# A change to a kernel

A Trainium2 kernel in raw Bass. Each change is traced through the code before it is run; then its result is given, and at the end why.

## The inputs

From the reference program:

~~~python
kernel_name = 'mk_gnn_ffn_d1_gnn_r16_8a17b1'
~~~

The reference program's inputs, by name, type and shape:

~~~text
x: float32 [6250, 256]
src: int32 [100000]
dst: int32 [100000]
L0_gnn_W_in: float32 [256, 256]
L0_gnn_b_in: float32 [256]
L0_gnn_Wl: float32 [4, 256, 256]
L0_gnn_bl: float32 [4, 256]
L0_gnn_Wg: float32 [4, 256, 256]
L0_gnn_bg: float32 [4, 256]
L0_gnn_gamma: float32 [4, 256]
L0_gnn_beta: float32 [4, 256]
L0_ffn_Wr: float32 [256, 8]
L0_ffn_br: float32 [8]
L0_ffn_W1: float32 [8, 256, 512]
L0_ffn_b1: float32 [8, 512]
L0_ffn_W2: float32 [8, 512, 256]
L0_ffn_b2: float32 [8, 256]
L0_ffn_gamma: float32 [256]
L0_ffn_beta: float32 [256]
~~~

## The kernel

This version passes the check below. Parts that the changes do not touch are left out, as marked.

~~~python
import concourse.bass as bass
from concourse import mybir
from contextlib import ExitStack
F32 = mybir.dt.float32
F16 = mybir.dt.float16
BF16 = mybir.dt.bfloat16
F8 = mybir.dt.float8e4
I32 = mybir.dt.int32
I16 = mybir.dt.int16
U32 = mybir.dt.uint32
U16 = mybir.dt.uint16
U8 = mybir.dt.uint8
ALU = mybir.AluOpType
ACT = mybir.ActivationFunctionType
AX = mybir.AxisListType.X
ds = bass.ds
P = 128
N = 6250
NE = 100000
D = 256
KC = D // P
T = -(-N // P)
LAST = N - (T - 1) * P
NB = -(-NE // P)
CH = -(-NB // P)
WIN = 18
STEP_LO, STEP_HI = 13, 17
SLOTS = STEP_HI + WIN
PAIRS = T // 2
COLS = -(-NB // WIN) * WIN
PK = 5
LANES = 11
PARTS = -(-P // LANES)
WP = -(-T * LANES // 4) * 4
HALFP = WP // 2
FIELDS = -(-T // PK)
W = PK * P
HALF = W // 2
MG = 4
MLOOP = (T - 1) // (2 * MG)
XT = 2 * MG
PLANES = 3
RING = 3
LOOP = (T - 1) // RING
LAYERS = 4
SEVEN = 7
XS = 4
assert T % SEVEN == 0
EX, FF, TOP = 8, 512, 2
FC = FF // P
PADDST = (T + 1) * P - P // 2 + 8
EPS = 1e-5
SPAN = 30000.0
ROWNORM = 16.0
CAPACITY = float(-(-N * 5 // (4 * EX)))
DIV = -(-2048 // LANES)
CONSTS = 13
SUP = RING
GR = LOOP + 1
ZSCALE = 1024.0
TINY = 1e-15
SCAN = 512
TURN_AT, PRODUCT_AT = 0, 8
GROUP = 4
STARTS = tuple(range(0, 48, GROUP)) + (47, 48)
WIDTHS = (GROUP,) * 11 + (3, 1, 1)
GROUPS = len(STARTS)
PAIRED = (0, 1) * 6 + (2, 1)
COLUMN = (0,) * 12 + (3, 0)
LOOPED = 5
FIRST_ORDER = (1, 2, 3, 4, 5, 0, 6)
PIECES = 32
FULLEST = 2040.0
BOUND_M, MEAN_M, CONTEXT_M = 30, 31, 36
PRODUCTS_AT = {"first": {4: 48, 20: "mean", 24: "context"}, "four": {4: 0, 14: 1, 24: 2, 34: 3},
               "three": {5: 0, 17: 1, 29: 2, 41: 3}, 12: {8: 44, 34: 45}, 13: {10: 46, 36: 47}}
def hold(eng, sem, value):
    eng.wait_ge(sem, value)
    eng.nop(nofuse=True)
class Steps:
    def __init__(self, eng, sem):
        self.eng, self.sem, self.base, self.k = eng, sem, 0, 0
    def at(self, base):
        self.base, self.k = base, 0
    def done(self, ins):
        ins.then_inc(self.sem, 1)
        self.k += 1
    def wait(self):
        self.eng.wait_ge(self.sem, self.base + self.k)
    def hold(self):
        hold(self.eng, self.sem, self.base + self.k)
def build(nc, x, src, dst, W_in, b_in, Wl, bl, Wg, bg, gamma, beta, Wr, br, W1, b1, W2, b2, fgamma, fbeta, out):
    assert all(e * DIV >> 11 == e // LANES for e in range(P)) and 2 * PARTS <= 24 and 2 * PAIRS == T - 1
    assert RING * LOOP == T - 1 and 2 * MG * MLOOP == T - 1 and NB <= 2 * 512 and FIELDS <= 10
    A = nc.dram_tensor("adjacency", [T, P, T, P // 4], I32).ap()
    AG = nc.dram_tensor("adjacency_general", [FIELDS * PK, PLANES, P, T + 1, P], BF16).ap()
    ctx = ExitStack()
    with ctx:
        def sb(name, shape, dt=F32):
            return ctx.enter_context(nc.sbuf_tensor(name, shape, dt))
        def sem(name):
            return ctx.enter_context(nc.semaphore(name))
        tab = sb("tab", [P, 2 * T, 2 * D], F16)
        tabf = tab[:, :, :].rearrange("p t f -> p (t f)").bitcast(F32)
        X = tabf[:, 0:T * D].rearrange("p (t f) -> p t f", f=D)
        H = tabf[:, T * D:].rearrange("p (t f) -> p t f", f=D)
# ... lines 107 to 113 left out
        def part(region, words, size):
            at[0] += words
            assert at[0] <= size
            return region[:, at[0] - words:at[0]]
        def scratch(words, place=None):
            return part(spare if place is None else place, words, T * D)
# ... lines 120 to 127 left out
        before = scratch(T)
# ... lines 129 to 132 left out
        SUPW = SUP * P
# ... lines 134 to 154 left out
        RW = 11200
        region = sb("region", [P, RW])
        at[0] = 0
        def work(*shape):
            words = 1
            for k in shape:
                words *= k
            return part(region, words, RW)
# ... lines 163 to 169 left out
        LW = 2 * LAYERS * KC * D + 2 * D
# ... lines 171 to 241 left out
        flag = sb("flag", [1, 1], I32)
        degp = sb("degp", [P, T])
        root = sb("root", [P, T])
        dinv = sb("dinv", [P, T])
        gmax = sb("gmax", [P, 2 * LAYERS])
        bound = sb("bound", [P, LAYERS])
        upscale = sb("upscale", [P, LAYERS])
        c_back = sb("c_back", [P, LAYERS * T])
        c_layer = sb("c_layer", [P, LAYERS])
        wbound = sb("wbound", [P, LAYERS + 1])
        s_scale = sb("s_scale", [P, 1])
        s_back = sb("s_back", [P, 1])
        wscale = sb("wscale", [P, LAYERS])
        c_write = sb("c_write", [P, LAYERS * T])
        nmax = sb("nmax", [P, 2])
        nstd = sb("nstd", [P, 1])
        mv_all = sb("mv_all", [P, T, 2])
        rstd_all = sb("rstd_all", [P, T])
        st = sb("st", [P, 6])
        mv = sb("mv", [P, 2])
        mv2 = sb("mv2", [P, 2])
        drel = [sb(f"drel{b}", [P, WIN], F16) for b in range(2)]
        xst = sb("xst", [P, 6])
        xmv = sb("xmv", [P, 2])
        xsd = sb("xsd", [P, 1])
        xrs = sb("xrs", [P, 1])
        xnb_bias = sb("xnb_bias", [P, 1])
        sd = sb("sd", [P, 1])
        rs = sb("rs", [P, 1])
        sd2 = sb("sd2", [P, 1])
        Wr_s = sb("Wr_s", [P, KC, EX])
        br_s = sb("br_s", [1, EX])
        mcol = sb("mcol", [P, KC])
        ra = sb("ra", [1, 12, EX])
        rscal = sb("rscal", [1, 3, 4])
        topi = sb("topi", [1, EX], U32)
        topw = sb("topw", [P, TOP])
        b1_s = sb("b1_s", [P, TOP, FC])
        fgam = sb("fgam", [P, D])
        fbet = sb("fbet", [P, D])
        bank = [ctx.enter_context(nc.psum_tensor(f"bank{i}", [P, 512], F32)) for i in range(8)]
        T3 = [bank[i][:, 0:D].rearrange("p (k n) -> p k n", k=KC) for i in range(8)]
        sums = [[bank[0], bank[1]], [bank[2], bank[3]], [bank[6], bank[7]]]
        def diag_of(t):
            return diag_s[:, t, :] if t < T // 2 else diag_more[:, t - T // 2, :]
        raw_set = sem("raw_set")
        edges_in = sem("edges_in")
        wts_in = sem("wts_in")
        x0_in = sem("x0_in")
        x_in = [sem(f"x_in{c}") for c in range(MLOOP)]
        const_set = sem("const_set")
        pool_step = sem("pool_step")
        dve_setup = sem("dve_setup")
        raw_cast = sem("raw_cast")
        edges_T = sem("edges_T")
        before_set = sem("before_set")
        starts_sum = sem("starts_sum")
        hot_ready = sem("hot_ready")
        drel_ready = sem("drel_ready")
        hot_d_ready = sem("hot_d_ready")
        hot_used = sem("hot_used")
        words_ready = sem("words_ready")
        masks_ready = sem("masks_ready")
        staged = sem("staged")
        a_written = [sem(f"a_written{h}") for h in range(2)]
        deg_done = sem("deg_done")
        bad_set = sem("bad_set")
        bad_sum = sem("bad_sum")
        flag_set = sem("flag_set")
        g_hot = sem("g_hot")
        g_used = sem("g_used")
        g_words = sem("g_words")
        g_masked = sem("g_masked")
        g_staged = sem("g_staged")
        g_written = sem("g_written")
        g_deg = sem("g_deg")
        norms_done = sem("norms_done")
        sqrt_asked = sem("sqrt_asked")
        sqrt_done = sem("sqrt_done")
        wsq_set = sem("wsq_set")
        scales_set = sem("scales_set")
        dve_x = sem("dve_x")
        xvar_ready = sem("xvar_ready")
        xstd_ready = sem("xstd_ready")
        xscale_ready = sem("xscale_ready")
        xn_ready = sem("xn_ready")
        xnT_done = sem("xnT_done")
        xnT_copied = sem("xnT_copied")
        in_mm = sem("in_mm")
        h0_ready = sem("h0_ready")
        h0_summed = sem("h0_summed")
        hi0_ready = sem("hi0_ready")
        tab_ready = sem("tab_ready")
        hsum_ready = sem("hsum_ready")
        dve_start = sem("dve_start")
        mean_done = sem("mean_done")
        mean_copied = sem("mean_copied")
        ctx_done = sem("ctx_done")
        a_in = [sem(f"a_in{c}") for c in range(T // SEVEN)]
        a_used = [sem(f"a_used{c}") for c in range(T // SEVEN - 1)]
        own_in = sem("own_in")
        diag_ready = sem("diag_ready")
        s_high = sem("s_high")
        s_low = sem("s_low")
        dve_big = sem("dve_big")
        big_set = sem("big_set")
        big_out = sem("big_out")
        plane_in = sem("plane_in")
        plane_used = sem("plane_used")
        agg_done = sem("agg_done")
        wl_in = sem("wl_in")
        wmax_set = sem("wmax_set")
        wsum_done = sem("wsum_done")
        wscale_set = sem("wscale_set")
        whi_done = sem("whi_done")
        wx_ready = sem("wx_ready")
        mm_done = sem("mm_done")
        dve_tile = sem("dve_tile")
        var_ready = sem("var_ready")
        std_ready = sem("std_ready")
        h_ready = sem("h_ready")
        hi_ready = sem("hi_ready")
        x2_in = [sem(f"x2_in{u}") for u in range(XS)]
        x1_ready = sem("x1_ready")
        dve_end = sem("dve_end")
        var2_ready = sem("var2_ready")
        std2_ready = sem("std2_ready")
        xsum = sem("xsum")
        xmean_done = sem("xmean_done")
        xmean_copied = sem("xmean_copied")
        logits_done = sem("logits_done")
        dve_route = sem("dve_route")
        exp_asked = sem("exp_asked")
        exp_done = sem("exp_done")
        top_ready = sem("top_ready")
        w_ready = sem("w_ready")
        w_spread = sem("w_spread")
        scan_in = [sem(f"scan_in{b}") for b in range(2)]
        scan_done = sem("scan_done")
        lim_set = sem("lim_set")
        lim_sum = sem("lim_sum")
        b1_in = sem("b1_in")
        off_set = sem("off_set")
        sel_ready = sem("sel_ready")
        g_scale_set = sem("g_scale_set")
        w1_in = [sem(f"w1_in{a}") for a in range(TOP)]
        b2_in = sem("b2_in")
        w2_in = sem("w2_in")
        w1_high = sem("w1_high")
        w1_split = sem("w1_split")
        w2_high = sem("w2_high")
        w2_split = sem("w2_split")
        ew_ready = sem("ew_ready")
        xf_ready = sem("xf_ready")
        xfT_done = sem("xfT_done")
        xfT_copied = sem("xfT_copied")
        xfT_split = sem("xfT_split")
        g_high = sem("g_high")
        g_split = sem("g_split")
        up_done = sem("up_done")
        gelu_done = sem("gelu_done")
        down_done = sem("down_done")
        y_taken = sem("y_taken")
        dve_ffn = sem("dve_ffn")
        fvar_ready = sem("fvar_ready")
        pool_ffn = sem("pool_ffn")
        frstd_ready = sem("frstd_ready")
        out_ready = sem("out_ready")
        out_out = [sem(f"out_out{u}") for u in range(RING)]
        block = ctx.enter_context(nc.Block())
        CX = 2
        CT = 6
        CE = 4
        CF = 8
        OUT_PER = [16 * (LOOP + 1), 16 * LOOP, 16 * LOOP]
        def spans(f):
            return f * PK, min(PK, T - f * PK)
        def looped_groups(eng, step, l, i0, i1):
            with eng.Fori(i0, i1) as i:
                for h in range(2):
                    step(l * GROUPS + (2 * i + h), l * T + (2 * GROUP * i + GROUP * h), 2 * i + h,
                         2 * GROUP * i + GROUP * h, h, GROUP, 0)
        def one_group(step, l, g):
            step(l * GROUPS + g, l * T + STARTS[g], g, STARTS[g], PAIRED[g], WIDTHS[g], COLUMN[g])
        def rows(t):
            return P if t < T - 1 else LAST
        def in_group(i):
            return min(SUP, T - i * SUP) if 0 <= i < GR else 0
        def tiles3(eng, step):
            with eng.Fori(0, LOOP) as i:
                for u in range(RING):
                    step(i * RING + u, i, u, P)
            step(T - 1, LOOP, 0, LAST)
        def columns_all(step):
            step(0, 0, 0)
            for i in range(MLOOP):
                for k in range(1, 2 * MG + 1):
                    step(i * (2 * MG) + k, k, i)
        def every_word(eng, step):
            with eng.Fori(0, T) as m:
                with eng.Fori(0, FIELDS) as g:
                    step(m * FIELDS + g, m, g)
        def read_flag(eng):
            eng.wait_ge(flag_set, 1)
            return eng.value_load(flag[0:1, 0:1], min_val=0, max_val=1)
        def layers(eng, one):
            one(0, 0, False)
            with eng.Fori(1, LAYERS - 1) as l:
                one(l, l * T, False)
            one(LAYERS - 1, (LAYERS - 1) * T, True)
# ... lines 452 to 482 left out
            def write(h, m0, slot, width):
                sp.wait_ge(staged, m0 + width + 1)
                sp.dma_start(A[:, :, ds(m0, width), :].rearrange("t p m s -> p t (m s)"),
                             stage32[h][:, :, slot:slot + width, :].rearrange("p t m s -> p t (m s)")).then_inc(a_written[h], 16)
# ... lines 487 to 495 left out
            def layer_weights():
                sp.dma_start(bg_s, bg.rearrange("(o l) f -> o l f", o=1).to_broadcast([P, LAYERS, D])).then_inc(wl_in, 16)
                sp.dma_start(Wl_s, Wl.rearrange("l (k p) f -> p l k f", p=P)).then_inc(wl_in, 16)
                sp.dma_start(b1_all[:], b1.rearrange("e (p c) -> p e c", c=FC)).then_inc(b1_in, 16)
                sp.dma_start(Wg_s, Wg.rearrange("l (k p) f -> p (l k) f", p=P)).then_inc(wl_in, 16)
            def own_blocks():
                for t in range(T):
                    sp.dma_start(own_a[:, t * P // 4:(t + 1) * P // 4].bitcast(I32),
                                 A[t:t + 1, :, t:t + 1, :].rearrange("o p m s -> (o p) (m s)")).then_inc(own_in, 16)
            def fast():
                def load(gi, g, t0, w, c):
                    sp.dma_start(A32_s[:, c, 0:w, :],
                                 A[ds(t0, w), :, c * SEVEN:(c + 1) * SEVEN, :].rearrange("d p m s -> p d (m s)")
                                 ).then_inc(a_in[c], 16)
                def load_group(gi, g, t0, w):
                    for c in range(T // SEVEN):
                        if c < T // SEVEN - 1:
                            sp.wait_ge(a_used[c], gi)
                        else:
                            sp.wait_ge(agg_done, gi)
                        load(gi, g, t0, w, c)
                def last_groups(l):
                    for g in range(2 * LOOPED + 1, GROUPS):
                        load_group(l * GROUPS + g, g, STARTS[g], WIDTHS[g])
# ... lines 520 to 532 left out
                def planes(n, m, g):
                    sp.wait_ge(g_staged, n + 2)
                    for k in range(PLANES):
                        sp.dma_start(AG[ds(g * PK, PK), k, :, ds(m, 1), :].rearrange("t p m s -> p t (m s)"),
                                     gstage[:, k, :].rearrange("p (t s) -> p t s", s=P)).then_inc(g_written, 16)
# ... lines 538 to 572 left out
            def store(t, i, u, r):
                sp.wait_ge(out_ready, t + SUP + 1)
                sp.dma_start(out[ds(t * P, r), :], xb[0:r, u, :]).then_inc(out_out[u], 16)
# ... lines 576 to 611 left out
            def again(t, u, r):
                hold(pool, x1_ready, t + 1)
                nc.gpsimd.dma_start(xb[0:r, u, :], x[ds(t * P, r), :]).then_inc(x2_in[u], 16)
# ... lines 615 to 618 left out
            def rsqrt(t):
                r = rows(t)
                hold(pool, fvar_ready, t + 1)
                nc.gpsimd.tensor_scalar(sd[0:r, :], mv[0:r, 1:2], EPS, 1.0, ALU.add, ALU.mult).then_inc(pool_ffn, 1)
                hold(pool, pool_ffn, t + 1)
                nc.gpsimd.tensor_tensor(rs[0:r, :], sd[0:r, :], half_c[0:r, :], ALU.pow).then_inc(frstd_ready, 1)
# ... lines 625 to 627 left out
        def _(dve):
# ... lines 629 to 639 left out
            dve.wait_ge(raw_cast, 1)
            own.done(v.reduce_max(block_max[:], rawf[:], AX))
            dve.wait_ge(const_set, CONSTS)
            for k in range(CH):
# ... lines 644 to 690 left out
            def freed(m, slot):
                q = m // 2 - 1
                return 2 * q * WIN + (slot + 1 if slot < STEP_LO else WIN + min(slot - STEP_LO, WIN - 1) + 1)
            def relative(m):
                start = dve.value_load(starts[0:1, m:m + 1], min_val=0, max_val=COLS - WIN)
                v.tensor_scalar(drel[m % 2][:], dstf[:, ds(start, WIN)], tile_base[:, m:m + 1], None,
                                ALU.subtract).then_inc(drel_ready, 1)
            def hot_rows(m):
                if m > 1:
                    dve.wait_ge(hot_used, (m - 1) * WIN)
                dve.wait_ge(drel_ready, m + 1)
                v.tensor_tensor(hot_d[m % 2], rep[:], drel[m % 2][:].unsqueeze(1).to_broadcast([P, P, WIN]),
                                ALU.is_equal).then_inc(hot_d_ready, 1)
# ... lines 704 to 718 left out
                        hot_rows(0)
                    if at == 1:
                        dve.wait_ge(x_in[i] if k else x0_in, 32 if k and i == MLOOP - 1 else 16)
                        x_own.done(v.bn_stats(xst[:], X[:, m, :]))
                    if at == 2:
                        x_own.hold()
                        v.bn_aggr(xmv[:], xst[:]).then_inc(xvar_ready, 1)
                    if k and at == 6:
                        mask(m - 1, (k - 1) % 2)
                    if m < T - 1 and at == 9:
                        relative(m + 1)
                    if at == 10:
                        dve.wait_ge(xstd_ready, m + 1)
                        if k:
                            dve.wait_ge(xn_ready, m)
                        x_own.done(v.reciprocal(xrs[:], xsd[:]))
                    if at == 11:
                        x_own.wait()
                        v.tensor_scalar(xnb_bias[:], xmv[:, 0:1], xrs[:], -1.0, ALU.mult, ALU.mult).then_inc(xscale_ready, 1)
                    if m < T - 1 and at == 12:
                        hot_rows(m + 1)
                assert x_own.k == CX
            def mask(m, a):
                dve.wait_ge(words_ready, m + 2)
                dve.wait_ge(staged, m + 1)
                for s in range(4):
                    v.tensor_scalar(masked16[:, s, :], words16[:, a, :], 2 * s, 0x0303, ALU.logical_shift_right,
                                    ALU.bitwise_and).then_inc(masks_ready, 1)
            columns_all(hots)
            mask(T - 1, (T - 1) % 2)
            dve.wait_ge(masks_ready, 4 * T)
            dve.wait_ge(wts_in, WTS)
            v.tensor_tensor(Wsq, Win_s[:], Win_s[:], ALU.mult).then_inc(wsq_set, 1)
            own.done(v.tensor_reduce(gmax[:], layer_rows[:, LAYERS:3 * LAYERS, :], AX, ALU.max, apply_absolute_value=True))
            own.done(v.tensor_reduce(nmax[:, 1:2], bin_s[:], AX, ALU.max, apply_absolute_value=True))
            own.wait()
            own.done(v.scalar_tensor_tensor(out=bound[:, 1:LAYERS], in0=gmax[:, 0:LAYERS - 1], scalar=ROWNORM,
                                            in1=gmax[:, LAYERS:2 * LAYERS - 1], op0=ALU.mult, op1=ALU.add))
            dve.wait_ge(norms_done, 1)
            v.reduce_max(nmax[:, 0:1], bank[2][:, 0:D], AX).then_inc(sqrt_asked, 1)
            dve.wait_ge(deg_done, MG + 1 + T + 1)
            own.done(v.tensor_scalar(degp[:], bank[6][:, 0:T], FULLEST, None, ALU.min))
            own.wait()
            own.done(v.reduce_sum(bad[:], degp[:], AX))
            own.wait()
            dve.sem_inc(bad_set, 1)
            dve.wait_ge(bad_sum, 1)
            v.tensor_scalar(flag[:], bank[4][0:1, 0:1], float(NE), None, ALU.not_equal).then_inc(flag_set, 1)
            def general():
                def word(n, m, g):
                    with dve.Fori(0, COLS // WIN) as i:
                        for j in range(WIN):
                            q = (n * (COLS // WIN) + i) * WIN + j
                            c = ds(i * WIN + j, 1)
                            dve.wait_ge(g_used, q + 1)
                            v.tensor_scalar(ghot_d[:, :, j], iota[:], tile_base[:, ds(m, 1)], dstf[:, c], ALU.add,
                                            ALU.is_equal)
                            v.tensor_scalar(ghot_s[:, j, :], iota_w[:], group_base[:, ds(g, 1)], srcf[:, c], ALU.add,
                                            ALU.is_equal).then_inc(g_hot, 1)
                    dve.wait_ge(g_words, n + 2)
                    dve.wait_ge(g_staged, n + 1)
                    for k in range(PLANES):
                        ins = v.tensor_scalar(gmasked[:, k, :], gwords, 0xFF << (8 * k), None, ALU.bitwise_and)
                    ins.then_inc(g_masked, 1)
                every_word(dve, word)
                dve.wait_ge(g_deg, T * FIELDS + 2)
                own_big = Steps(dve, dve_big)
                own_big.done(v.tensor_scalar(big_int, bank[6][:, 0:T], 1.0, None, ALU.add))
                for k in range(PLANES):
                    own_big.wait()
                    own_big.done(v.tensor_scalar(big_part[:, k, :], big_int, 0xFF << (8 * k), None, ALU.bitwise_and))
                    own_big.wait()
                    own_big.done(v.tensor_copy(big_f[:, k, :], big_part[:, k, :]))
                own_big.wait()
                with dve.Fori(0, T) as t:
                    dve.wait_ge(big_out, (t + 1) * (16 * PLANES))
                    for k in range(PLANES):
                        ins = v.tensor_scalar(big_diag[:, k, :], ident[:], big_f[:, k, ds(t, 1)], None, ALU.mult)
                    ins.then_inc(big_set, 1)
                dve.wait_ge(big_out, 16 * PLANES * (T + 1))
            f = read_flag(dve)
            with dve.If(f == 1):
                general()
            v.tensor_scalar(degp[:], bank[6][:, 0:T], 1.0, None, ALU.add).then_inc(sqrt_asked, 1)
            dve.wait_ge(sqrt_done, 1)
            own.done(v.scalar_tensor_tensor(out=bound[:, 0:1], in0=nstd[:], scalar=ROWNORM, in1=nmax[:, 1:2],
                                            op0=ALU.mult, op1=ALU.add))
            own.wait()
            own.done(v.tensor_scalar(bound[:], bound[:], 1e-30, 1.0 / SPAN, ALU.max, ALU.mult))
            own.wait()
            own.done(v.reciprocal(upscale[:], bound[:]))
            own.wait()
            dve.wait_ge(sqrt_done, 2)
            own.done(v.reciprocal(dinv[:], root[:]))
            own.wait()
            own.done(v.tensor_scalar(c_write[:, 0:T], dinv[:], upscale[:, 0:1], None, ALU.mult))
            own.wait()
            dve.sem_inc(scales_set, 1)
            for l in range(1, LAYERS):
                own.done(v.tensor_scalar(c_write[:, l * T:(l + 1) * T], dinv[:], upscale[:, l:l + 1], None, ALU.mult))
            own.done(v.reduce_max(wbound[:, LAYERS:LAYERS + 1], degp[:], AX))
            own.wait()
            def low(n, to, h, at, made):
                dve.wait_ge(made, n + 1)
                v.scalar_tensor_tensor(out=tab[:, to, D:2 * D], in0=h, scalar=c_write[:, ds(at, 1)],
                                       in1=tab[:, to, 0:D], op0=ALU.mult, op1=ALU.subtract).then_inc(tab_ready, 1)
            def add_rows(t, h):
                return v.scalar_tensor_tensor(out=hsum[:], in0=h, scalar=valid[:, ds(t, 1)], in1=hsum[:],
                                              op0=ALU.mult, op1=ALU.add)
            def first_low(t):
                low(t, T + t, X[:, t, :], t, hi0_ready)
            with dve.Fori(0, T // SEVEN) as i:
                for k in range(SEVEN):
                    first_low(i * SEVEN + k)
            dve.wait_ge(h0_summed, 1)
            own.done(v.tensor_copy(hsum[:], bank[5][:, D:2 * D]))
            own.wait()
            dve.wait_ge(tab_ready, T)
            dve.sem_inc(hsum_ready, 1)
            dve.wait_ge(wl_in, 48)
            v.tensor_reduce(wbound[:, 0:LAYERS], Wl_s.rearrange("p l k f -> p l (k f)"), AX, ALU.max,
                            apply_absolute_value=True).then_inc(wmax_set, 1)
            def diagonal(t):
                v.scalar_tensor_tensor(out=diag_of(t), in0=ident[:], scalar=degp[:, t:t + 1], in1=own_a8[:, t, :], op0=ALU.mult,
                                       op1=ALU.add).then_inc(diag_ready, 1)
            dve.wait_ge(own_in, 16 * T)
            for t in range(T // 2):
                diagonal(t)
            dve.wait_ge(wsum_done, 1)
            own.done(v.tensor_scalar(s_back[:], bank[6][:, LAYERS:LAYERS + 1], 2.0, None, ALU.mult))
            own.done(v.tensor_scalar(wbound[:, 0:LAYERS], bank[6][:, 0:LAYERS], 1e-30, 1.0 / SPAN, ALU.max, ALU.mult))
            own.wait()
            v.reciprocal(wscale[:], wbound[:, 0:LAYERS]).then_inc(wscale_set, 1)
            own.done(v.reciprocal(s_scale[:], s_back[:]))
            own.done(v.scalar_tensor_tensor(out=c_layer[:], in0=wbound[:, 0:LAYERS], scalar=s_back[:], in1=bound[:], op0=ALU.mult,
                                            op1=ALU.mult))
            own.wait()
            for l in range(LAYERS):
                own.done(v.tensor_scalar(c_back[:, l * T:(l + 1) * T], dinv[:], c_layer[:, l:l + 1], None, ALU.mult))
            for l in range(LAYERS):
                dve.wait_ge(whi_done, l + 1)
                own.done(v.scalar_tensor_tensor(out=Wx[:, 1, l, :, :], in0=Wl_s[:, l, :, :], scalar=wscale[:, l:l + 1],
                                                in1=Wx[:, 0, l, :, :], op0=ALU.mult, op1=ALU.subtract))
            own.wait()
            own.done(v.tensor_tensor(blg[:], blg[:], bg_s, ALU.add))
            own.wait()
            for t in range(T // 2, T):
                diagonal(t)
            dve.wait_ge(diag_ready, T)
            dve.sem_inc(wx_ready, 1)
            tile_own = Steps(dve, dve_tile)
            end_own = Steps(dve, dve_end)
            start_own = Steps(dve, dve_start)
            def moments(t):
                end_own.at(t * CE)
                hold(dve, x1_ready, t + XS + 1)
                end_own.done(v.bn_stats(st[:], H[:, t, :]))
                end_own.hold()
                end_own.done(v.bn_aggr(mv2[:], st[:]))
                end_own.wait()
                v.tensor_copy(mv_all[:, t, :], mv2[:]).then_inc(var2_ready, 1)
            def normal(t):
                end_own.at(t * CE + 2)
                dve.wait_ge(std2_ready, t + 1)
                end_own.done(v.reciprocal(rstd_all[:, ds(t, 1)], sd2[:]))
                end_own.wait()
                end_own.done(v.tensor_scalar(Zg, H[:, t, :], mv_all[:, t, 0:1], rstd_all[:, ds(t, 1)],
                                             ALU.subtract, ALU.mult))
                end_own.wait()
                add_rows(t, Zg).then_inc(xsum, 1)
            def one(l, n0, last):
                here, there = ((l + 1) & 1) * T, (l & 1) * T
                first = isinstance(l, int) and l == 0
                def start():
                    start_own.at(l * 2)
                    dve.wait_ge(ctx_done, l + 1)
                    start_own.done(v.tensor_tensor(bias[:], bank[5][:, D:2 * D], blg[:, l, :], ALU.add))
                    start_own.done(v.memset(hsum[:], 0.0))
                    start_own.hold()
                def split(gi, pair, w, col):
                    for k in range(KC):
                        dve.wait_ge(s_high, gi * KC + (k + 1))
                        v.scalar_tensor_tensor(out=sT[:, 1, k, col * P:(col + w) * P], in0=sums[pair][k][:, 0:w * P],
                                               scalar=s_scale[:], in1=sT[:, 0, k, col * P:(col + w) * P], op0=ALU.mult,
                                               op1=ALU.subtract).then_inc(s_low, 1)
                def norm(n, t, g, d, between=None):
                    late = last and not (isinstance(t, int) and t == 0)
                    if late:
                        moments(t - 1)
                        normal(t - 1)
                    tile_own.at(n * CT)
                    dve.wait_ge(mm_done, n + 1)
                    tile_own.done(v.scalar_tensor_tensor(out=Z, in0=bank[4][:, 0:D], scalar=c_back[:, ds(n, 1)],
                                                         in1=bias[:], op0=ALU.mult, op1=ALU.add))
                    tile_own.wait()
                    tile_own.done(v.tensor_scalar(Zn, Z, 0.0, None, ALU.max))
                    tile_own.hold()
                    tile_own.done(v.bn_stats(st[:], Zn))
                    tile_own.hold()
                    v.bn_aggr(mv[:], st[:]).then_inc(var_ready, 1)
                    if between:
                        between()
                    dve.wait_ge(std_ready, n + 1)
                    tile_own.done(v.reciprocal(rs[:], sd[:]))
                    tile_own.wait()
                    tile_own.done(v.tensor_scalar(Z, Zn, mv[:, 0:1], rs[:], ALU.subtract, ALU.mult))
                    tile_own.wait()
                    tile_own.done(v.tensor_tensor(Zg, Z, gam[:, l, :], ALU.mult))
                    tile_own.wait()
                    assert tile_own.k == CT
                    v.tensor_tensor(hf, Zg, bet[:, l, :], ALU.add).then_inc(h_ready, 1)
                    dve.wait_ge(h_ready, n + 1)
                    if not last:
                        add_rows(t, hf)
                        low(n, there + t, hf, n + T, hi_ready)
                        return
                    dve.wait_ge(x2_in[d], 16 * (g + 1))
                    v.tensor_tensor(H[:, t, :], hf, xb[:, d, :], ALU.add).then_inc(x1_ready, 1)
                def group(gi, n0, g, t0, pair, w, col, scan=False):
                    split(gi, pair, w, col)
                    if isinstance(g, int) and g == 0:
                        start()
                    for d in range(w):
                        piece = None
                        if scan:
                            def piece(b=d % 2):
                                q = 2 * g + d // 2
                                dve.wait_ge(scan_in[b], q * 16 + 16)
                                v.tensor_reduce(w_lim[:, ds(q + b * 2 * EX, 1)], scan_s[b], AX, ALU.max,
                                                apply_absolute_value=True).then_inc(scan_done, 1)
                        norm(n0 + d, t0 + d, g, d, piece)
                def scanned(*to):
                    group(*to, scan=first)
                one_group(scanned, l, 0)
# ... lines 953 to 962 left out
                def last_split():
                    split(l * GROUPS + 13, PAIRED[13], WIDTHS[13], COLUMN[13])
# ... lines 965 to 972 left out
                if first:
# ... lines 974 to 976 left out
                    dve.wait_ge(b1_in, 16)
                    v.tensor_reduce(e_lim[:, 2 * EX:], b1_all[:], AX, ALU.max, apply_absolute_value=True).then_inc(lim_set, 1)
            layers(dve, one)
            dve.wait_ge(xsum, T)
# ... lines 981 to 1001 left out
            def softmax(a, b, width, k):
                own.done(v.reduce_max(rscal[:, k, 0:1], a, AX))
                own.wait()
                v.tensor_scalar(rscal[:, k, 1:2], rscal[:, k, 0:1], -1.0, None, ALU.mult).then_inc(exp_asked, 1)
                dve.wait_ge(exp_done, k + 1)
                own.done(v.reciprocal(rscal[:, k, 3:4], rscal[:, k, 2:3]))
                own.wait()
                own.done(v.tensor_scalar(b, ra[:, 8, 0:width], rscal[:, k, 3:4], None, ALU.mult))
                own.wait()
# ... lines 1011 to 1023 left out
            def choose(a):
                e = dve.value_load(topi[0:1, a:a + 1], min_val=0, max_val=EX - 1)
                v.tensor_copy(e_sel[:, a, :].unsqueeze(2), e_tab[:, :, ds(e, 1)]).then_inc(sel_ready, 1)
            def xf_low(t):
                i, u, r = t // SUP, t % SUP, rows(t)
                dve.wait_ge(xfT_copied, t + 1)
                v.scalar_tensor_tensor(out=xfT[:, i % 2, 1, :, u * P:u * P + r], in0=T3[3 + u % 2][:, :, 0:r],
                                       scalar=ZSCALE, in1=xfT[:, i % 2, 0, :, u * P:u * P + r], op0=ALU.mult,
                                       op1=ALU.subtract).then_inc(xfT_split, 1)
            k = TOP
            own.done(v.reduce_max(rscal[:, k, 0:1], t8[:, 0:TOP], AX))
            own.wait()
            v.tensor_scalar(rscal[:, k, 1:2], rscal[:, k, 0:1], -1.0, None, ALU.mult).then_inc(exp_asked, 1)
# ... lines 1037 to 1048 left out
            def w1_low(a):
                for k in range(a * KC, (a + 1) * KC):
                    dve.wait_ge(w1_high, k + 1)
                    v.scalar_tensor_tensor(out=W1x[:, 1, k, :], in0=W1_s[:, k, :], scalar=e_sel[:, a, 0:1],
                                           in1=W1x[:, 0, k, :], op0=ALU.mult, op1=ALU.subtract).then_inc(w1_split, 1)
            def w2_low(a):
                dve.wait_ge(w2_high, a + 1)
                v.scalar_tensor_tensor(out=W2x[:, 1, a, :, :], in0=W2_s[:, a, :, :], scalar=e_sel[:, a, 1:2],
                                       in1=W2x[:, 0, a, :, :], op0=ALU.mult, op1=ALU.subtract).then_inc(w2_split, 1)
            def g_low(i, f):
                q, w = i * TOP * FC + f, in_group(i) * P if in_group(i) == SUP else LAST
                dve.wait_ge(g_high, q + 1)
                v.scalar_tensor_tensor(out=gx[:, i % 2, 1, f, 0:w], in0=gT[:, q % RING, 0:w],
                                       scalar=g_scale[:, f // FC:f // FC + 1], in1=gx[:, i % 2, 0, f, 0:w], op0=ALU.mult,
                                       op1=ALU.subtract).then_inc(g_split, 1)
            def gathered(t):
                u, r = t % SUP, rows(t)
                dve.wait_ge(down_done, t + 1)
                v.scalar_tensor_tensor(out=Zg[0:r], in0=bank[5 + u][0:r, 0:D], scalar=y_scale[0:r, :],
                                       in1=xf_s[0:r, t % (4 * SUP), :], op0=ALU.mult, op1=ALU.add).then_inc(y_taken, 1)
                hold(dve, y_taken, t + 1)
                own.done(v.bn_stats(st[0:r, :], Zg[0:r]))
                own.hold()
                v.bn_aggr(mv[0:r, :], st[0:r, :]).then_inc(fvar_ready, 1)
# ... lines 1073 to 1089 left out
            own.wait()
            own.done(v.reduce_max(e_most[:, 0:1], e_reach[:], AX))
            own.wait()
            own.done(v.tensor_scalar(e_most[:, 1:2], e_most[:, 0:1], 1.0 / SPAN, None, ALU.mult))
# ... lines 1094 to 1128 left out
                def mine(f):
                    if i < GR:
                        g_low(i, f)
                def before(u, step):
                    if u < in_group(i - 1):
                        step((i - 1) * SUP + u)
                def turned(u):
                    if u < in_group(i + 1):
                        xf_low((i + 1) * SUP + u)
# ... lines 1138 to 1142 left out
                turned(0)
                mine(2)
                if late:
                    result((i - 1) * SUP - 1)
                before(0, gathered)
                mine(3)
                before(0, result)
                mine(4)
                turned(1)
                mine(5)
                turned(2)
                before(1, gathered)
                mine(6)
                before(1, result)
                mine(7)
                if i == 0:
                    b2_rows()
                    for a in range(TOP):
                        w2_low(a)
            for i in range(GR + 1):
                ffn(i)
        @block.scalar
        def _(act):
            a = nc.scalar
            act.sem_inc(scan_done, 2)
            for s in (staged, words_ready, g_words, g_staged):
                act.sem_inc(s, 1)
            def unpack(m, k, i, between=None):
                h, slot = k // MG % 2, k % MG
                if slot == 0:
                    act.wait_ge(a_written[h], 16 * (i + k // (2 * MG) + 1))
                    act.wait_ge(deg_done, m + 1)
                for f in sorted(range(PARTS), key=lambda f: f % 4):
                    n = min(LANES, P - f * LANES)
                    if f < 4:
                        hold(act, masks_ready, m * 4 + f + 1)
                    counts = masked8[:, f % 4, 0:T * LANES, f // 4].rearrange("p (t s) -> p t s", s=LANES)
                    ins = a.activation(stage[h][:, :, slot, f * LANES:f * LANES + n], counts[:, :, 0:n], ACT.Copy,
                                       saturate=False)
                    if between and f == 4:
                        between()
                ins.then_inc(staged, 1)
            def h0(t):
                hold(act, in_mm, t + 1)
                a.activation(X[:, t, :], bank[7][:, 0:D], ACT.Copy).then_inc(h0_ready, 1)
            def extract(m, k, i):
                act.wait_ge(xvar_ready, m + 1)
                a.activation(xsd[:], xmv[:, 1:2], ACT.Sqrt, bias=eps_c[:]).then_inc(xstd_ready, 1)
                if k:
                    act.wait_ge(xnT_done, m)
                    a.activation(xnT[:], T3[4], ACT.Copy).then_inc(xnT_copied, 1)
                    unpack(m - 1, k - 1, i)
                hold(act, xscale_ready, m + 1)
                a.activation(xnb[:], X[:, m, :], ACT.Identity, scale=xrs[:], bias=xnb_bias[:]).then_inc(xn_ready, 1)
                if k:
                    h0(m - 1)
                act.wait_ge(hot_used, (m + 1) * WIN)
                for half in range(2):
                    ins = a.activation(words[:, k % 2, half * HALFP:(half + 1) * HALFP],
                                       bank[k % 2 * 2 + half][:, 0:HALFP], ACT.Copy)
                ins.then_inc(words_ready, 1)
            columns_all(extract)
            def last_rows():
                act.wait_ge(xnT_done, T)
                a.activation(xnT[:], T3[4], ACT.Copy).then_inc(xnT_copied, 1)
            unpack(T - 1, 2 * MG, MLOOP - 1, last_rows)
            h0(T - 1)
            act.wait_ge(sqrt_asked, 1)
            a.activation(nstd[:], nmax[:, 0:1], ACT.Sqrt).then_inc(sqrt_done, 1)
            def general():
                act.wait_ge(a_written[0], 16 * (MLOOP + 2))
                act.wait_ge(a_written[1], 16 * (MLOOP + 2))
                def word(n, m, g):
                    act.wait_ge(g_used, (n + 1) * COLS + WIN)
                    act.wait_ge(g_masked, n + 1)
                    for half in range(2):
                        ins = a.activation(gwords[:, half * HALF:(half + 1) * HALF], bank[half][:, 0:HALF], ACT.Copy)
                    ins.then_inc(g_words, 1)
                    act.wait_ge(g_masked, n + 2)
                    act.wait_ge(g_written, (n + 1) * (16 * PLANES))
                    act.wait_ge(g_deg, n + 1)
                    ins = a.activation(gstage, gmasked, ACT.Copy)
                    ins.then_inc(g_staged, 1)
                every_word(act, word)
                act.wait_ge(g_written, 16 * PLANES * (T * FIELDS + 1))
            f = read_flag(act)
            with act.If(f == 1):
                general()
            act.wait_ge(sqrt_asked, 2)
            a.activation(root[:], degp[:], ACT.Sqrt).then_inc(sqrt_done, 1)
            def high(n, to, h, at, asked, done):
                act.wait_ge(asked, n + 1)
                a.activation(tab[:, to, 0:D], h, ACT.Copy, scale=c_write[:, ds(at, 1)]).then_inc(done, 1)
            act.wait_ge(a_written[0], 16 * (MLOOP + 2))
            act.wait_ge(a_written[1], 16 * (MLOOP + 2))
            act.wait_ge(scales_set, 1)
            with act.Fori(0, T // SEVEN) as i:
                for k in range(SEVEN):
                    t = i * SEVEN + k
                    a.activation(tab[:, T + t, 0:D], X[:, t, :], ACT.Copy, scale=c_write[:, ds(t, 1)]).then_inc(hi0_ready, 1)
            act.wait_ge(wscale_set, 1)
            for l in range(LAYERS):
                a.activation(Wx[:, 0, l, :, :], Wl_s[:, l, :, :], ACT.Copy, scale=wscale[:, l:l + 1]).then_inc(whi_done, 1)
            def mean_copy(l):
                act.wait_ge(mean_done, l + 1)
                a.activation(mean_s, T3[5], ACT.Copy).then_inc(mean_copied, 1)
            act.wait_ge(wx_ready, 1)
            def spread(t):
                act.wait_ge(var2_ready, t + 1)
                a.activation(sd2[:], mv_all[:, t, 1:2], ACT.Sqrt, bias=eps_c[:]).then_inc(std2_ready, 1)
            def one(l, n0, last):
                there = (l & 1) * T
                first = isinstance(l, int) and l == 0
                mean_copy(l)
                def high_sums(gi, free, pair, w, col):
                    act.wait_ge(agg_done, gi + 1)
                    if not (isinstance(free, int) and free == 0):
                        act.wait_ge(mm_done, free)
                    for k in range(KC):
                        a.activation(sT[:, 0, k, col * P:(col + w) * P], sums[pair][k][:, 0:w * P], ACT.Copy,
                                     scale=s_scale[:]).then_inc(s_high, 1)
                def norm(n, t, between=None):
                    if last and not (isinstance(t, int) and t == 0):
                        spread(t - 1)
                    act.wait_ge(var_ready, n + 2)
                    a.activation(sd[:], mv[:, 1:2], ACT.Sqrt, bias=eps_c[:]).then_inc(std_ready, 1)
                    if between:
                        between()
                    if not last:
                        high(n, there + t, hf, n + T, h_ready, hi_ready)
                def fetch(q):
                    act.wait_ge(scan_done, q * 2 + 2)
                    for b, w in enumerate((W1, W2)):
                        a.dma_start(scan_s[b], w.rearrange("e a b -> (e a b)").rearrange("(c p f) -> c p f", p=P, f=SCAN)[
                            ds(q, 1), :, :].rearrange("o p f -> (o p) f")).then_inc(scan_in[b], 16)
                def group(gi, n0, g, t0, pair, w, col, scan=False):
                    if scan:
                        fetch(2 * g)
                    high_sums(gi, n0, pair, w, col)
                    for d in range(w):
                        norm(n0 + d, t0 + d)
                        if scan and d == 1:
                            fetch(2 * g + 1)
                def scanned(*to):
                    group(*to, scan=first)
                one_group(scanned, l, 0)
                one_group(scanned, l, 1)
                looped_groups(act, scanned, l, 1, PIECES // (2 * GROUP))
                for g in range(PIECES // GROUP, 2 * LOOPED + 1):
                    one_group(group, l, g)
                n0, t0 = l * T + STARTS[11], STARTS[11]
                high_sums(l * GROUPS + 11, n0, PAIRED[11], WIDTHS[11], COLUMN[11])
                norm(n0, t0)
                norm(n0 + 1, t0 + 1)
                high_sums(l * GROUPS + 12, n0, PAIRED[12], WIDTHS[12], COLUMN[12])
                norm(n0 + 2, t0 + 2)
                def last_sums():
                    high_sums(l * GROUPS + 13, n0 + 1, PAIRED[13], WIDTHS[13], COLUMN[13])
                norm(n0 + 3, t0 + 3, last_sums)
                norm(n0 + 4, t0 + 4)
                if last:
                    spread(T - 1)
            layers(act, one)
            act.wait_ge(xmean_done, 1)
            a.activation(mcol[:], bank[5][:, 0:KC], ACT.Copy).then_inc(xmean_copied, 1)
            def xf(t):
                r = rows(t)
                if t >= 4 * SUP:
                    act.wait_ge(y_taken, t - 4 * SUP + 1)
                a.activation(xf_s[0:r, t % (4 * SUP), :], H[0:r, t, :], ACT.Identity, scale=rstd_all[0:r, t:t + 1],
                             bias=off_all[0:r, t:t + 1]).then_inc(xf_ready, 1)
            def xf_high(t):
                i, u, r = t // SUP, t % SUP, rows(t)
                act.wait_ge(xfT_done, t + 1)
                a.activation(xfT[:, i % 2, 0, :, u * P:u * P + r], T3[3 + u % 2][:, :, 0:r], ACT.Copy,
                             scale=ZSCALE).then_inc(xfT_copied, 1)
            def exponent(k, row, width):
                act.wait_ge(exp_asked, k + 1)
                a.activation(ra[:, 8, 0:width], ra[:, row, 0:width], ACT.Exp, bias=rscal[:, k, 1:2],
                             accum_out=rscal[:, k, 2:3]).then_inc(exp_done, 1)
            exponent(0, 0, EX)
            act.wait_ge(off_set, 1)
            for u in range(SUP):
                xf(u)
            exponent(1, 6, EX)
            for u in range(SUP - 1):
                xf_high(u)
            exponent(2, 7, TOP)
            a.activation(idle_gelu[:], rscal[:, 0, 0:1], ACT.Gelu)
            def w1_high_part(e):
                act.wait_ge(sel_ready, e + 1)
                act.wait_ge(w1_in[e], 32)
                for k in range(e * KC, (e + 1) * KC):
                    a.activation(W1x[:, 0, k, :], W1_s[:, k, :], ACT.Copy, scale=e_sel[:, e, 0:1]).then_inc(w1_high, 1)
            def w2_high_part(e):
                act.wait_ge(w2_in, 16 * TOP)
                a.activation(W2x[:, 0, e, :, :], W2_s[:, e, :, :], ACT.Copy, scale=e_sel[:, e, 1:2]).then_inc(w2_high, 1)
            def gelu(i, f):
                q, e, w = i * TOP * FC + f, f // FC, in_group(i) * P if in_group(i) == SUP else LAST
                act.wait_ge(up_done, q + 1)
                if q >= RING:
# ... lines 1344 to 1352 left out
            AHEAD = (3, 6, 7)
# ... lines 1354 to 1372 left out
        def _(pe):
# ... lines 1374 to 1388 left out
            def clear(start):
                return mm(bank[6][:, 0:FIELDS * PK], zero_b[:], zero_b[:, 0:FIELDS * PK], start=start, stop=not start)
            def degrees(m, k):
                h, slot = k // MG % 2, k % MG
                hold(pe, staged, m + 2)
                for t in range(T):
                    ins = mm(bank[6][:, t:t + 1], stage[h][:, t, slot, :], one_b[:], start=False, stop=False)
                ins.then_inc(deg_done, 1)
# ... lines 1397 to 1418 left out
            def turn(t):
                pe.wait_ge(xn_ready, t + 1)
                for k in range(KC):
                    ins = nc.tensor.transpose(T3[4][:, k, :], xnb[:, k * P:(k + 1) * P], ident[:])
                ins.then_inc(xnT_done, 1)
            def product(t):
                pe.wait_ge(xnT_copied, t + 1)
                if isinstance(t, int) and t == 0:
                    pe.wait_ge(wts_in, WTS)
                mm(bank[7][:, 0:D], ones[0:1, :], bin_s[0:1, :], start=True, stop=False)
                for k in range(KC):
                    ins = mm(bank[7][:, 0:D], xnT[:, k, :], Win_s[:, k, :], start=False, stop=k == KC - 1)
                ins.then_inc(in_mm, 1)
            def add_mean(t, weights):
                pe.wait_ge(h0_ready, t + 1)
                return mm(bank[5][:, D:2 * D], weights[:], X[:, t, :], start=False,
                          stop=isinstance(t, int) and t == T - 1)
# ... lines 1436 to 1453 left out
                    def blocks(i, start, stop):
                        for j in range(WIN):
                            q = (n * (COLS // WIN) + i) * WIN + j
                            pe.wait_ge(g_hot, q + 1)
                            for half in range(2):
                                ins = mm(bank[half][:, 0:HALF], ghot_d[:, :, j], ghot_s[:, j, half * HALF:(half + 1) * HALF],
                                         start=start and j == 0, stop=stop and j == WIN - 1)
                            ins.then_inc(g_used, 1)
# ... lines 1462 to 1477 left out
            def product_u(n, l, col):
                if isinstance(n, int) and n == 0:
                    pe.wait_ge(wx_ready, 1)
                pe.wait_ge(var_ready, n + 1)
                parts = [(a, b, k) for a, b in ((0, 0), (0, 1), (1, 0)) for k in range(KC)]
                for q, (a, b, k) in enumerate(parts):
                    ins = mm(bank[4][:, 0:D], sT[:, a, k, col * P:(col + 1) * P], Wx[:, b, l, k, :], start=q == 0,
                             stop=q == len(parts) - 1)
                ins.then_inc(mm_done, 1)
            def mean(l):
                pe.wait_ge(hsum_ready, l + 1)
                for k in range(KC):
                    ins = mm(T3[5][:, k, :], hsum[:, k * P:(k + 1) * P], mean_w[:] if l else ident[:], start=True,
                             stop=True)
                ins.then_inc(mean_done, 1)
            def weight_bound():
                pe.wait_ge(wmax_set, 1)
                mm(bank[6][:, 0:LAYERS + 1], ones[:], wbound[:], start=True, stop=True).then_inc(wsum_done, 1)
            def context(l):
                pe.wait_ge(mean_copied, l + 1)
                for k in range(KC):
                    ins = mm(bank[5][:, D:2 * D], mean_s[:, k, :], Wg_s[:, l * KC + k, :], start=k == 0, stop=k == KC - 1)
                ins.then_inc(ctx_done, 1)
            def fast():
                def product_of(l, g, t):
                    pe.wait_ge(s_low, 4 + (l * GROUPS + g + 1) * KC)
                    product_u(l * T + t, l, COLUMN[g] + t - STARTS[g])
# ... lines 1505 to 1611 left out
            def turn(t):
                u, r = t % SUP, rows(t)
                pe.wait_ge(xf_ready, t + 1)
                if t > 1:
                    pe.wait_ge(xfT_split, t - 2 if u == 1 else t - 1 if u == 2 else t)
                for k in range(KC):
                    ins = nc.tensor.transpose(T3[3 + u % 2][:, k, 0:r], xf_s[0:r, t % (4 * SUP), k * P:(k + 1) * P],
                                              ident[0:r, 0:r])
                ins.then_inc(xfT_done, 1)
# ... lines 1621 to 1624 left out
            SPLIT = ((0, 0), (0, 1), (1, 0))
# ... lines 1626 to 1666 left out
WTS = 16 * (2 + 3 + 4)
_INS = ["x", "src", "dst", "L0_gnn_W_in", "L0_gnn_b_in", "L0_gnn_Wl", "L0_gnn_bl", "L0_gnn_Wg", "L0_gnn_bg",
        "L0_gnn_gamma", "L0_gnn_beta", "L0_ffn_Wr", "L0_ffn_br", "L0_ffn_W1", "L0_ffn_b1", "L0_ffn_W2", "L0_ffn_b2",
        "L0_ffn_gamma", "L0_ffn_beta"]
def kernel(**inputs):
# ... lines 1672 to 1676 left out
    for name in _INS:
        a = np.ascontiguousarray(inputs[name])
        arrays[f"in_{name}"] = a
        args.append(nc.dram_tensor(f"in_{name}", a.shape, mybir.dt.from_np(a.dtype), kind="ExternalInput").ap())
    out = nc.dram_tensor("out", [N, D], F32, kind="ExternalOutput").ap()
# ... lines 1682 to 1685 left out
~~~

## The check

Each version is built for the chip and then run in the instruction-level simulator with its race detector on. The run must end, and the outputs must be finite and agree with the reference within bounds. A version can fail by a data race, a semaphore race, a deadlock, NaN or inf, wrong values, a read of memory that it has not written, or a refusal by the build. The simulator fills memory that was never written with NaN and refuses most reads of bytes that still belong to an earlier tile.

## Change 1, to the kernel above

~~~diff
--- before.py
+++ after.py
@@ -343,6 +343,7 @@
         diag_ready = sem("diag_ready")
         s_high = sem("s_high")
         s_low = sem("s_low")
+        s_rooted = sem("s_rooted")
         dve_big = sem("dve_big")
         big_set = sem("big_set")
         big_out = sem("big_out")
@@ -816,7 +817,11 @@
             dve.sem_inc(scales_set, 1)
             for l in range(1, LAYERS):
                 own.done(v.tensor_scalar(c_write[:, l * T:(l + 1) * T], dinv[:], upscale[:, l:l + 1], None, ALU.mult))
-            own.done(v.reduce_max(wbound[:, LAYERS:LAYERS + 1], degp[:], AX))
+            own.done(v.reduce_max(s_back[:], degp[:], AX))
+            own.wait()
+            own.done(v.tensor_tensor(s_scale[:], s_back[:], s_back[:], ALU.mult))
+            own.wait()
+            own.done(v.tensor_tensor(wbound[:, LAYERS:LAYERS + 1], s_scale[:], s_scale[:], ALU.mult))
             own.wait()
             def low(n, to, h, at, made):
                 dve.wait_ge(made, n + 1)
@@ -844,11 +849,13 @@
             dve.wait_ge(own_in, 16 * T)
             for t in range(T // 2):
                 diagonal(t)
-            dve.wait_ge(wsum_done, 1)
-            own.done(v.tensor_scalar(s_back[:], bank[6][:, LAYERS:LAYERS + 1], 2.0, None, ALU.mult))
+            dve.wait_ge(s_rooted, 1)
             own.done(v.tensor_scalar(wbound[:, 0:LAYERS], bank[6][:, 0:LAYERS], 1e-30, 1.0 / SPAN, ALU.max, ALU.mult))
             own.wait()
             v.reciprocal(wscale[:], wbound[:, 0:LAYERS]).then_inc(wscale_set, 1)
+            dve.wait_ge(s_rooted, 2)
+            own.done(v.tensor_scalar(s_back[:], s_back[:], 2.02, None, ALU.mult))
+            own.wait()
             own.done(v.reciprocal(s_scale[:], s_back[:]))
             own.done(v.scalar_tensor_tensor(out=c_layer[:], in0=wbound[:, 0:LAYERS], scalar=s_back[:], in1=bound[:], op0=ALU.mult,
                                             op1=ALU.mult))
@@ -1240,6 +1247,10 @@
                 for k in range(SEVEN):
                     t = i * SEVEN + k
                     a.activation(tab[:, T + t, 0:D], X[:, t, :], ACT.Copy, scale=c_write[:, ds(t, 1)]).then_inc(hi0_ready, 1)
+            act.wait_ge(wsum_done, 1)
+            a.activation(s_back[:], bank[6][:, LAYERS:LAYERS + 1], ACT.Sqrt).then_inc(s_rooted, 1)
+            act.wait_ge(s_rooted, 1)
+            a.activation(s_back[:], s_back[:], ACT.Sqrt).then_inc(s_rooted, 1)
             act.wait_ge(wscale_set, 1)
             for l in range(LAYERS):
                 a.activation(Wx[:, 0, l, :, :], Wl_s[:, l, :, :], ACT.Copy, scale=wscale[:, l:l + 1]).then_inc(whi_done, 1)
~~~

### Trace

1. Diff by hunk.
 - Hunk 1 adds the semaphore `s_rooted`.
 - Hunk 2 (DVE setup): the per-partition maximum of `degp` goes to `s_back` rather than `wbound[:, 4:5]`. It is squared into `s_scale`, and that is squared into `wbound[:, 4:5]`.
 - Hunk 3 (DVE, after the first 24 diagonals): the wait on `wsum_done` becomes a wait on `s_rooted >= 1`. The read of `bank[6]` column 4 goes away. After `wscale` comes a wait for 2, then `s_back *= 2.02` in place, then `own.wait()`.
 - Hunk 4 (ACT, after the `hi0_ready` loop): wait for `wsum_done`, Sqrt of `bank[6]` column 4 into `s_back`, wait for `s_rooted >= 1`, then Sqrt of `s_back` in place.

2. Semaphore space. LOOP is 16, MLOOP is 6 and T // SEVEN is 7. The printed list with its arrays (6, 2, 7, 6, 4, 2, 2, 3) comes to about 148. One more is about 149, against the 256 on the core, of which some are reserved. No tensor is added, since `s_back` and `s_scale` were already [P, 1] F32. The growth is likely closed.

3. Hunk 2 on DVE. Does each step see the previous one's result? The order is `reduce_max(s_back)`, `own.wait()`, `s_scale = s_back*s_back`, `own.wait()`, `wbound[:, 4] = s_scale*s_scale`, `own.wait()`. The VectorE page warns that the pipeline drain does not make a same-engine read-after-write safe. Here `done` increments `dve_setup` on each instruction and `wait` asks for the full count, so every link is fenced. `degp` was written with `sqrt_asked`, ACT answered with `sqrt_done` 2, and DVE waited for 2 before this point. All operands are F32 in SBUF starting at partition 0, so both inputs lie in one quadrant.

4. Step counts. Hunk 2 adds two `own.done` calls. Hunk 3 removes one and adds one. The later `own.wait()` lines use the running `k`, so they follow the shift. Waits on `dve_setup` by other engines in omitted lines cannot be judged here; in the printed lines only `own` uses that counter.

5. PE side. `weight_bound` waits for `wmax_set` 1. That increment comes from the `tensor_reduce` into `wbound[:, 0:4]`, which DVE issues after the `own.wait()` covering column 4. The matmul with `ones` reads all five columns, each of them written. It has `start=True`, so its own columns are overwritten and nothing stale is added. Column 4 of `bank[6]` becomes the sum over 128 partitions of max^4.

6. Could ACT write `s_back` while DVE still reads it for the square? That square finished before DVE passed its `own.wait()`, hence before `wmax_set`, PE's `wsum_done` and ACT's wait. The chain is complete. A shared scratch of this kind was the main suspicion, and these waits settle it.

7. PSUM bank 6. ACT reads column 4, and DVE reads columns 0 to 3 of the same bank. The PSUM page says two engines on one bank and quadrant collide even when both only read. DVE's `tensor_scalar` stands behind `s_rooted >= 1`, which is attached to the Sqrt that reads the bank, so that read is complete. The second Sqrt touches only SBUF. DVE's read is thus also transitively after `wsum_done`, which replaces the removed wait. A later PE write to bank 6 that was ordered after DVE's read is thereby ordered after ACT's read too.

8. ACT in-place root. First Sqrt: `s_rooted` 1. ACT waits for 1, reads and rewrites `s_back`, and gives 2. DVE waits for 2 before `tensor_scalar(s_back, s_back, 2.02)`. Can a wait be met by a different increment? Both increments come from ACT, and the second is issued only after the first has landed, so the value 1 always means the first root and 2 the second. No clear exists in the printed lines.

9. After that, `own.wait()` covers the scaled `s_back`, and also the `wbound` maximum from before. Then `reciprocal(s_scale, s_back)` and `c_layer` read finished values. The old square in `s_scale` had been read out by the fenced `wbound` write. ACT's `high_sums` reads `s_scale` only after `wx_ready`, and DVE's `own.wait()` calls come before that increment. There is no race.

10. Deadlock. Does ACT's new wait on `wsum_done` come too early? What DVE needs before `wmax_set` is `hi0_ready` up to 49 (ACT's loop just before), `h0_summed`, `tab_ready`, which DVE itself supplies, and `wl_in` 48. ACT formerly waited at this place for `wscale_set`, which itself needed `wsum_done`; hence nothing ACT does later could be needed for `wsum_done`. DVE then waits for `s_rooted` 1, gives `wscale_set`, and waits for 2. ACT reaches 2 without needing `wscale_set`. No cycle.

11. Values: is the new scale still an upper bound? The fourth root of the sum of max^4 is at least the largest `degp`. Before, the factor was 2 times the plain sum of 128 maxima, which is much larger. A row of the aggregation holds in-degree counts plus `degp` on the diagonal (`diagonal` adds `ident * degp` to the own block), so its weight is at most 2·degp − 1. Table entries are built to stay near SPAN = 30000, so a scaled sum is at most about 30000·2/2.02 = 29703. If `sT` is fp16 (its declaration is omitted), 65504 is well above that. The tables' Sqrt errors of some tens of ULP, halved by the next root, are far under the 1% that 2.02 gives.

12. Scale consistency. `s_scale = 1/s_back`, and `c_layer = wbound * s_back * bound`. Both use the same 2.02-scaled value, so the factor cancels in `c_back` whatever its exact size. The smaller divisor gives larger halves in `sT`, which helps the low part.

13. Range of the fourth power. A degree near 40 gives 2.6e6, times 128 about 3e8. Even a degree of 1e5 gives 1e20, summed 1.3e22, inside fp32. `degp` is at least 1 from the `+1.0`, so no zero reaches the reciprocal. Sqrt from PSUM to SBUF in F32 is legal for ScalarE, and the call form matches `nstd`.

14. Weighing. No fault remains. The riskiest access is ACT's read of `bank[6]` next to DVE's read of the same bank; `dve.wait_ge(s_rooted, 1)` closes it. The forecast is a pass, with the leftover doubt in omitted lines.

Verdict before the run: it passes the check (chance of passing: 93 in 100).

### Result

The version passed the check.

## Why change 1 passed

A near version failed with a data race:

~~~text
PsumBankConflict: PSUM bank conflict (core 0): Activation READ(bank6) and the earlier DVE READ(bank6) both use PSUM bank 6, partitions 0-31, and nothing orders them: the earlier instruction is DVE instruction #1478 and engine Activation is only synchronized with DVE instructions through #1453.
[cut]
~~~

From that version to this one:

~~~diff
--- before.py
+++ after.py
@@ -850,5 +850,5 @@
             for t in range(T // 2):
                 diagonal(t)
-            dve.wait_ge(wsum_done, 1)
+            dve.wait_ge(s_rooted, 1)
             own.done(v.tensor_scalar(wbound[:, 0:LAYERS], bank[6][:, 0:LAYERS], 1e-30, 1.0 / SPAN, ALU.max, ALU.mult))
             own.wait()
~~~

After PE's `weight_bound`, two engines read `bank[6]`: ACT takes column `LAYERS` for the first Sqrt, and DVE takes columns `0:LAYERS` for `wbound`. Both become ready on `wsum_done`, so that semaphore orders each reader after the matmul but not the two readers against each other. `dve.wait_ge(s_rooted, 1)` does: the increment sits on the Sqrt that reads the bank, so DVE starts after that read is complete, and it still implies `wsum_done`.

The near version differs in one line, `dve.wait_ge(wsum_done, 1)`. Its message names an Activation READ and an earlier DVE READ, both of bank 6, partitions 0-31, unordered; DVE #1478 is likely the `tensor_scalar` into `wbound`, as no columns are printed. The later `dve.wait_ge(s_rooted, 2)` comes after that read, too late to help.

The deciding rule is in both the message and the Trainium skill's PSUM page: two engines may not use one bank and quadrant at once, even for two reads of disjoint columns. That page measured an error and mostly wrong data for ScalarE with VectorE reads on trn2; the near version on a chip is not run. In the kernel before the change, DVE alone read the result of `weight_bound` in the printed lines, so `wsum_done` was enough.

The trace in hindsight. The forecast was right. Step 7 decided it: it sets the two reads of `bank[6]` side by side, cites the read-with-read rule and closes it with the wait on `s_rooted`, and the near version's message bears that out. A recount gives 116 single semaphores and 32 in arrays, so 148 and then 149; 30000·2/2.02 is 29703; the fourth powers in step 13 hold. Steps 3 and 4 rest on a left-out line where `own` is bound to `dve_setup`, and step 11 says that the declaration of `sT` is left out. The result settles, for the simulator on these inputs and the paths they take, the doubts about omitted waits and the range of `sT`; it settles nothing about a chip.

To carry over. When a change gives a second engine a read of a PSUM bank that another engine already reads, check that one read is ordered before the other, as here by a semaphore attached to the first read; a shared wait on the matmul does not order the two readers, even on disjoint columns.
